# A change to a kernel

A Trainium2 kernel in Tile. Each change is traced through the code before it is run; then its result is given, and at the end why.

## The inputs

The reference program's inputs, by name, type and shape:

~~~text
x: float32 [1, 384, 192, 192]
L0_conv_w_qkv: float32 [1152, 384]
L0_conv_b_qkv: float32 [1152]
L0_conv_w_dw: float32 [1152, 1, 3, 3]
L0_conv_b_dw: float32 [1152]
L0_conv_w_proj: float32 [384, 384]
L0_conv_b_proj: float32 [384]
L0_conv_temperature: float32 [8, 1, 1]
L0_conv_a1: float32 [1]
L0_conv_a2: float32 [1]
L0_conv_a3: float32 [1]
L0_conv_a4: float32 [1]
L1_conv_w0: float32 [384, 1, 13, 13]
L1_conv_w1: float32 [384, 1, 5, 5]
L1_conv_w2: float32 [384, 1, 7, 7]
L1_conv_w3: float32 [384, 1, 5, 5]
L1_conv_w4: float32 [384, 1, 3, 3]
L1_conv_w5: float32 [384, 1, 3, 3]
L1_conv_w6: float32 [384, 1, 3, 3]
L1_conv_bn0: float32 [4, 384]
L1_conv_bn1: float32 [4, 384]
L1_conv_bn2: float32 [4, 384]
L1_conv_bn3: float32 [4, 384]
L1_conv_bn4: float32 [4, 384]
L1_conv_bn5: float32 [4, 384]
L1_conv_bn6: float32 [4, 384]
~~~

## The kernel

This version passes the check below. Parts that the changes do not touch are left out, as marked.

~~~python
from contextlib import ExitStack
import concourse.bass as bass
import concourse.tile as tile
from concourse import mybir
from concourse._compat import with_exitstack
F32 = mybir.dt.float32
AF = mybir.ActivationFunctionType
ALU = mybir.AluOpType
AX = mybir.AxisListType
PSUM = bass.MemoryType.PSUM
DRAM = bass.MemoryType.DRAM
P = 128
C = 384
NJ = C // P
H = W = 192
HW = H * W
HS = WS = 96
NG = 32
HEADS = 8
CH = C // HEADS
NPR = HEADS // 2
KEEP = (CH // 2, CH * 2 // 3, CH * 3 // 4, CH * 4 // 5)
BRANCHES = ((5, 1), (7, 1), (5, 2), (3, 3), (3, 4), (3, 5))
K0 = 13
PAD = K0 // 2
NS = 112
UQ = 4
MR = H // UQ
BR, BC = 8, 16
NT, NBQ = H // BR, W // BC
# ... lines 31 to 34 left out
ME = MR // NE
TE = NT // NE
WP = W + 16
ZS = 24 * BC
AV_BLOCKS = [
# ... lines 40 to 50 left out
def tile_attn_then_large_kernel_conv(ctx: ExitStack, tc: tile.TileContext, a: dict, out: bass.AP):
    nc = tc.nc
    x = a["x"]
    const = ctx.enter_context(tc.tile_pool(name="const", bufs=1))
    dram = ctx.enter_context(tc.tile_pool(name="dram", bufs=1, space=DRAM))
    sums = dram.tile([C, HS * WS], F32, name="sums")
    pds = [dram.tile([2, P, HS // 2 * WS], F32, name=f"pd{j}") for j in range(NJ)]
    zds = [dram.tile([P, UQ * 32, ZS], F32, name=f"zd{j}") for j in range(NJ)]
    KX = BC - 1 + K0 + 32 - K0
    wfd = dram.tile([C, KX * K0], F32, name="wfd")
    ident = const.tile([P, P], F32, name="ident")
# ... lines 62 to 67 left out
    def rsqrt(pool, v, eps, name, least=None):
        shape = list(v.shape)
        ve = pool.tile(shape, F32, name=f"{name}_ve")
        if least is None:
            nc.vector.tensor_scalar(ve, v, eps, None, ALU.add)
        else:
            nc.vector.tensor_scalar(ve, v, least, None, ALU.max)
        sd = pool.tile(shape, F32, name=f"{name}_sd")
        nc.scalar.activation(sd, ve, AF.Sqrt)
        r = pool.tile(shape, F32, name=f"{name}_r")
        nc.vector.reciprocal(r, sd)
        t = pool.tile(shape, F32, name=f"{name}_t")
        nc.vector.tensor_mul(t, r, r)
        nc.vector.tensor_mul(t, t, ve)
        nc.vector.tensor_scalar(t, t, -0.5, 1.5, ALU.mult, ALU.add)
        nc.vector.tensor_mul(r, r, t)
        return r
    def group_stats(pool, psum, mv, name):
        ps = psum.tile([NG, 1], F32, tag="gs", name=f"{name}_ps")
# ... lines 87 to 92 left out
        pb = psum.tile([P, NJ, 1], F32, tag="gs", name=f"{name}_pb")
# ... lines 94 to 101 left out
        pv = psum.tile([NG, 1], F32, tag="gs", name=f"{name}_pv")
# ... lines 103 to 107 left out
        sb = pool.tile([NG, 2], F32, name=f"{name}_sb")
# ... lines 109 to 112 left out
        pc = psum.tile([P, NJ, 2], F32, tag="gs", name=f"{name}_pc")
# ... lines 114 to 122 left out
    gn0 = const.tile([P, NJ, 2], F32, name="gn0")
    mv0 = const.tile([P, NJ, 2], F32, name="mv0")
    with (
        tc.tile_pool(name="s1", bufs=1) as s1,
        tc.tile_pool(name="sx", bufs=4) as sx,
        tc.tile_pool(name="s_ps", bufs=2, space=PSUM) as s_ps,
    ):
        stats = s1.tile([P, NJ, HW // 512, 6], F32, name="stats")
        FB = 4608
        for j in range(NJ):
            for b in range(HW // FB):
                xt = sx.tile([P, FB], F32, name=f"xs_{j}_{b}", tag="xs")
# ... lines 135 to 142 left out
        scale = rsqrt(s1, bn[:, :, 3, :], 1e-5, "bn")
        nc.vector.tensor_mul(scale, scale, bn[:, :, 0, :])
        sh = s1.tile([P, NJ, 7], F32, name="sh")
        nc.vector.tensor_mul(sh, bn[:, :, 2, :], scale)
        nc.vector.tensor_sub(sh, bn[:, :, 1, :], sh)
        nc.vector.tensor_reduce(shift, sh, AX.X, ALU.add)
        wf = s1.tile([P, NJ, KX, K0], F32, name="wf")
        nc.gpsimd.memset(wf, 0.0)
        wbs = []
        for i, (k, _) in enumerate(((K0, 1),) + BRANCHES):
# ... lines 153 to 156 left out
            wbs.append(wb)
        c0 = BC - 1
        for j in range(NJ):
            nc.vector.tensor_scalar(wf[:, j, c0 : c0 + K0, :], wbs[0][:, j], scale[:, j, 0:1], None, ALU.mult)
            for i, (k, r) in enumerate(BRANCHES):
                o = PAD - r * (k - 1) // 2
                n = r * (k - 1) + 1
                zv = wf[:, j, c0 + o : c0 + o + n : r, o : o + n : r]
                nc.vector.scalar_tensor_tensor(zv, wbs[i + 1][:, j], scale[:, j, i + 1 : i + 2], zv, ALU.mult, ALU.add)
        nc.gpsimd.dma_start(
            out=wfd.rearrange("(j p) s -> p j s", p=P), in_=wf.rearrange("p j x y -> p j (x y)")
        )
        for j in range(NJ):
            nc.vector.bn_aggr(mv0[:, j, :], stats[:, j].rearrange("p n s -> p (n s)"))
        nc.vector.tensor_copy(gn0, in_one(group_stats(s1, s_ps, mv0, "g0")))
    mv1 = const.tile([P, NJ, 2], F32, name="mv1")
    pre = const.tile([P, NJ, 2], F32, name="pre")
    bpj = const.tile([P, NJ], F32, name="bpj")
    quarter = const.tile([P, NJ], F32, name="quarter")
    ctx_z, ctx_bd, ctx_l1 = ExitStack(), ExitStack(), ExitStack()
    with ExitStack() as ctx_v:
        vpool = ctx_v.enter_context(tc.tile_pool(name="vpool", bufs=1))
        NM = 3 * NJ
# ... lines 180 to 515 stand in the diff
            tc.tile_pool(name="b1_ps", bufs=2, space=PSUM) as b1_ps,
        ):
            nc.sync.dma_start(out=bpj, in_=a["b_proj"])
            stats = b1.tile([P, NJ, NBB, 6], F32, name="stats_s")
            def load_sums(b):
                sm = bx.tile([P, NJ, NBK], F32, tag="sm", name=f"sm_{b}")
                nc.sync.dma_start(
                    out=sm, in_=sums[:, b * NBK : (b + 1) * NBK].rearrange("(j p) n -> p j n", p=P)
                )
                return sm
            with tc.manual_schedule():
                sms = [load_sums(b) for b in range(2)]
                for b in range(NBB):
                    if b + 2 < NBB:
                        sms.append(load_sums(b + 2))
                    pss = []
                    for i in range(NJ):
                        ps = b1_ps.tile([P, NBK], F32, tag=f"av{i}", name="av")
                        js = AV_BLOCKS[i]
                        for j in js:
                            nc.tensor.matmul(
                                ps,
                                lhsT=bd[:, j, i * P : (i + 1) * P],
                                rhs=v[:, j, b * RB : (b + 1) * RB, :].rearrange("p r w -> p (r w)"),
                                start=(j == js[0]),
                                stop=(j == js[-1]),
                            )
                        pss.append(ps)
# ... lines 544 to 547 left out
                    sm = sms.pop(0)
# ... lines 549 to 554 left out
            nc.vector.reciprocal(t, gn0[:, :, 0])
            nc.vector.tensor_scalar(quarter, t, 0.25, None, ALU.mult)
            nc.vector.tensor_mul(t, t, gn0[:, :, 1])
            nc.vector.tensor_sub(pre[:, :, 0], bpj, t)
            nc.vector.tensor_mul(t, mvs[:, :, 1], quarter)
            nc.vector.tensor_mul(t, t, quarter)
# ... lines 561 to 567 stand in the diff
        l1a = ctx_l1.enter_context(tc.tile_pool(name="l1a", bufs=1, side="right"))
        d1 = ctx_l1.enter_context(tc.tile_pool(name="d1", bufs=1, side="right"))
        d_ps = ctx_l1.enter_context(tc.tile_pool(name="d_ps", bufs=1, space=PSUM))
        l_ps = ctx_l1.enter_context(tc.tile_pool(name="l_ps", bufs=4, space=PSUM))
        par = l1.tile([P, KK, NJ, 2], F32, name="par")
        edge = l1.tile([P, 2, KK, NJ, 2], F32, name="edge")
        cb = l1.tile([P, C], F32, name="cb")
        xn, xp = [], []
        def patches(pool, i):
            t = pool.tile([P, ME + 1, WP], F32, name=f"xn{i}")
            nc.gpsimd.memset(t, 0.0)
            xn.append(t)
            t = pool.tile([P, CC, NQ, NBQ], F32, name=f"xp{i}")
            nc.gpsimd.memset(t, 0.0)
            xp.append(t)
        patches(l1, 0)
        mask = l1.tile([P, UQ, BC], F32, name="mask")
        nc.vector.tensor_copy(mask, ident.rearrange("p (u c) -> p u c", u=UQ)[:, :, PAD : PAD + BC])
        sdb = l1.tile([P, C], F32, name="sdb")
        inside = d1.tile([P, 2], F32, name="inside")
        nc.vector.tensor_reduce(inside[:, 0:1], ident.rearrange("p (a e) -> p e a", e=NE)[:, 1:NE], AX.XY, ALU.add)
# ... lines 589 to 591 left out
        idv = ident.rearrange("p (k c) -> p k c", c=CC)
        def derive(i, stats):
# ... lines 594 to 596 left out
            yield
            yield
# ... lines 599 to 607 left out
            js = range(max(0, i - 1), i + 1)
            for j in js:
# ... lines 610 to 614 left out
                ps = d_ps.tile([P, 2, P], F32, tag="gs", name=f"shp{j}")
# ... lines 616 to 632 left out
                        pp = d_ps.tile([P, KK, NJ * 2], F32, tag="gs", name="pp")
# ... lines 634 to 647 left out
        raws, ups, taps = {}, {}, {}
# ... lines 649 to 652 left out
        def load_rows(k):
# ... lines 654 to 659 left out
            j, kk = divmod(k, KK)
            pd = pds[j]
            for u in range(UQ):
                o = x.offset + k * CC * HW + (u - 2) * W
                rows = ME * UQ * W
# ... lines 665 to 686 left out
        def load_taps(k):
            wt = taps[k] = rotate("wt", k, [P, CC, ZS], 3)
            j, kk = divmod(k, KK)
# ... lines 690 to 701 left out
        def normalize1(k, i):
            j, kk = divmod(k, KK)
            raw, t = raws[k], xn[k % 2]
            m0, m1, pr = ((1, ME, par), (0, 1, edge[:, 0]), (ME, ME + 1, edge[:, 1]))[i]
            nc.scalar.activation(
# ... lines 707 to 709 left out
                bias=pr[:, kk, j, 1:2],
                scale=pr[:, kk, j, 0:1],
            )
        def arrange(k, n=ME):
            t, d = xn[k % 2], xp[k % 2]
            for s0, n in [(ME, 1)] + [(g, n) for g in range(0, ME, n)]:
                row = t[:, s0, :]
                at = d[:, :, 1 + s0, :]
# ... lines 718 to 726 left out
        def convolve(k, c, co):
            wt, d = taps[k], xp[k % 2]
            ps = l_ps.tile([P, NT, NBQ], F32, tag="conv", name="conv")
            for g in range(NGR):
                o = (NGR - 1 - g) * UQ * BC
                nc.tensor.matmul(
                    ps,
# ... lines 734 to 739 left out
            nc.scalar.activation(co[:, c], ps, AF.Identity, bias=cb[:, cc : cc + 1])
        def finish(k, co, lo):
            o = lo.tile([P, TE, 2, W], F32, tag="o", name=f"o_{k}")
            at, of = o[:, 0], co[:, :, 0, :]
            nc.vector.transpose(
                bass.AP(at.tensor, at.offset, [list(at.ap[0]), [2 * W, TE], [BC, NBQ], [W, 2], [1, BC]]),
                bass.AP(
                    of.tensor,
                    of.offset,
                    [list(of.ap[0]), [NBQ, TE], [1, NBQ], [NT * NBQ, CC], [TE * NBQ, NE]],
                ),
            )
            for u in range(UQ):
                nc.gpsimd.dma_start(
                    out=bass.AP(
                        out.tensor,
                        out.offset + k * CC * HW + 2 * u * W,
                        [[ME * UQ * W, CC * NE], [BR * W, TE], [1, 2 * W]],
                    ),
                    in_=o[u * 32 : (u + 1) * 32].rearrange("p t y w -> p t (y w)"),
                )
        running = []
        def advance():
            for g in list(running):
# ... lines 764 to 775 stand in the diff
                def load_sum(n):
                    i, b = divmod(n, NBB)
                    smj[n] = by.tile([P, NBK], F32, tag="smj", name=f"smj_{n}", bufs=5)
                    nc.sync.dma_start(out=smj[n], in_=sums[i * P : (i + 1) * P, b * NBK : (b + 1) * NBK])
                for n in range(4):
                    load_sum(n)
                for n in range(NJ * NBB):
                    i, b = divmod(n, NBB)
                    if n + 4 < NJ * NBB:
                        load_sum(n + 4)
                    if b == 0 and i > 0:
                        running.append(derive(i - 1, stats1))
                    advance()
                    ps = b2_ps.tile([P, NBK], F32, tag="pj", name="pj")
                    for j in range(NJ):
                        nc.tensor.matmul(
                            ps,
                            lhsT=wp[:, j, i * P : (i + 1) * P],
# ... lines 794 to 797 left out
                    pj = by.tile([P, 2, RB // 2, WS], F32, tag="pjs", name="pjs")
                    nc.scalar.activation(
                        pj.rearrange("p y r w -> p r y w"),
                        ps.rearrange("p (r y w) -> p r y w", y=2, w=WS),
                        AF.Identity,
                        bias=bpj[:, i : i + 1],
# ... lines 804 to 832 left out
    with (
        tc.tile_pool(name="l2", bufs=1) as l2,
        tc.tile_pool(name="more", bufs=1) as more,
        tc.tile_pool(name="lo", bufs=2) as lo,
    ):
        pools["more"] = more
        with tc.manual_schedule():
# ... lines 840 to 846 left out
            last = None
            for k in range(NK):
# ... lines 849 to 867 left out
                last = co
# ... lines 869 to 897 left out
    rows = np.zeros((NG, 2, NS), f)
# ... lines 899 to 911 left out
~~~

## The check

Each version is built for the chip and then run in the instruction-level simulator with its race detector on. The run must end, and the outputs must be finite and agree with the reference within bounds. A version can fail by a data race, a semaphore race, a deadlock, NaN or inf, wrong values, a read of memory that it has not written, or a refusal by the build. The simulator fills memory that was never written with NaN and refuses most reads of bytes that still belong to an earlier tile. Tile gives a tile its slot at its first write; tiles of one tag take their slots in the order in which the code first writes them, while other ready work may be reordered; a deadlock over slots is found when the kernel is built.

## Change 1, to the kernel above

~~~diff
--- before.py
+++ after.py
@@ -180,336 +180,403 @@
         R = 4
         NB = HS // R
         SR = 2
+        P2 = 2 * CH
+        NEG = -(2.0**127)
         v = vpool.tile([P, NJ, HS, WS], F32, name="v")
         ssq = vpool.tile([P, 2 * NJ, NB], F32, name="ssq")
-        with tc.tile_pool(name="gram", bufs=1, space=PSUM) as gps:
-            gram = gps.tile([2 * CH, NPR, 2 * CH], F32, name="gram")
-            with (
-                tc.tile_pool(name="a2", bufs=1) as a2,
-                tc.tile_pool(name="ax", bufs=4) as ax,
-                tc.tile_pool(name="aw", bufs=1) as aw,
-                tc.tile_pool(name="qkvps", bufs=2, space=PSUM) as qkvps,
-                tc.tile_pool(name="trps", bufs=2, space=PSUM) as trps,
-                tc.tile_pool(name="jps", bufs=1, space=PSUM) as jps,
-            ):
-                wq = a2.tile([P, NJ, 3 * C], F32, name="wq")
-                nc.sync.dma_start(out=wq, in_=a["wqkvT"].rearrange("(j p) o -> p j o", p=P))
-                bq = a2.tile([P, NM], F32, name="bq")
-                nc.scalar.dma_start(out=bq, in_=a["b_qkv"])
-                wd = a2.tile([P, NM, 9], F32, name="wd")
-                nc.scalar.dma_start(out=wd, in_=a["w_dw"].rearrange("(m p) t -> p m t", p=P))
-                bdw = a2.tile([P, NM], F32, name="bdw")
-                nc.scalar.dma_start(out=bdw, in_=a["b_dw"])
-                gap = a2.tile([P, 7 * BC], F32, name="gap")
-                nc.gpsimd.memset(gap, 0.0)
-                def clear(n):
-                    j, n = divmod(n, 2 * UQ)
-                    u, below = divmod(n, 2)
-                    o, k = ((4 + u + K0) * BC, 7 - u) if below else (0, 4 + u)
-                    zd = zds[j]
-                    nc.gpsimd.dma_start(
-                        out=bass.AP(
-                            zd.tensor, zd.offset + u * 32 * ZS + o, [[UQ * 32 * ZS, P], [ZS, 32], [1, k * BC]]
-                        ),
-                        in_=gap[:, : k * BC].unsqueeze(1).to_broadcast([P, 32, k * BC]),
+        ctx_a, ctx_qk = ExitStack(), ExitStack()
+        gps = ctx_a.enter_context(tc.tile_pool(name="gram", bufs=1, space=PSUM))
+        gram = gps.tile([2 * CH, NPR, 2 * CH], F32, name="gram")
+        a2 = ctx_a.enter_context(tc.tile_pool(name="a2", bufs=1))
+        ax = ctx_a.enter_context(tc.tile_pool(name="ax", bufs=4))
+        aw = ctx_a.enter_context(tc.tile_pool(name="aw", bufs=1))
+        qkvps = ctx_a.enter_context(tc.tile_pool(name="qkvps", bufs=2, space=PSUM))
+        a1 = ctx_qk.enter_context(tc.tile_pool(name="a1", bufs=1))
+        trps = ctx_qk.enter_context(tc.tile_pool(name="trps", bufs=2, space=PSUM))
+        jps = ctx_qk.enter_context(tc.tile_pool(name="jps", bufs=1, space=PSUM))
+        zp = ctx_z.enter_context(tc.tile_pool(name="zp", bufs=1, side="right"))
+        wqk = a1.tile([P, NJ, 2 * C], F32, name="wqk")
+        wv = a2.tile([P, NJ, C], F32, name="wv")
+        wqkv = a["wqkvT"].rearrange("(j p) o -> p j o", p=P)
+        nc.sync.dma_start(out=wqk, in_=wqkv[:, :, : 2 * C])
+        nc.sync.dma_start(out=wv, in_=wqkv[:, :, 2 * C :])
+        bq = a2.tile([P, NM], F32, name="bq")
+        nc.scalar.dma_start(out=bq, in_=a["b_qkv"])
+        wd = a2.tile([P, NM, 9], F32, name="wd")
+        nc.scalar.dma_start(out=wd, in_=a["w_dw"].rearrange("(m p) t -> p m t", p=P))
+        bdw = a2.tile([P, NM], F32, name="bdw")
+        nc.scalar.dma_start(out=bdw, in_=a["b_dw"])
+        gap = a2.tile([P, 7 * BC], F32, name="gap")
+        nc.gpsimd.memset(gap, 0.0)
+        def clear(n):
+            j, n = divmod(n, 2 * UQ)
+            u, below = divmod(n, 2)
+            o, k = ((4 + u + K0) * BC, 7 - u) if below else (0, 4 + u)
+            zd = zds[j]
+            nc.gpsimd.dma_start(
+                out=bass.AP(
+                    zd.tensor, zd.offset + u * 32 * ZS + o, [[UQ * 32 * ZS, P], [ZS, 32], [1, k * BC]]
+                ),
+                in_=gap[:, : k * BC].unsqueeze(1).to_broadcast([P, 32, k * BC]),
+            )
+        pool_t = []
+        for m in range(NM):
+            pt = (a1 if m < 2 * NJ else a2).tile([P, R + 2, WS + 2], F32, name=f"pooled{m}")
+            nc.gpsimd.memset(pt, 0.0)
+            pool_t.append(pt)
+        def rows(b):
+            k0 = 1 if b == 0 else 0
+            return k0, R - k0, R - k0 + (1 if b == NB - 1 else 0)
+        xts, accs = {}, {}
+        def load(B, sb):
+            row0 = (B % NB * R + sb * SR) * 2
+            xt = ax.tile([P, NJ, 2 * SR * W], F32, tag="xt", name=f"xt_{B}_{sb}")
+            nc.sync.dma_start(
+                out=xt,
+                in_=x[:, row0 * W : (row0 + 2 * SR) * W].rearrange("(j p) n -> p j n", p=P),
+            )
+            xts[B, sb] = xt
+        def normalize(B, sb, j):
+            xt = xts[B, sb]
+            nc.scalar.activation(xt[:, j], xt[:, j], AF.Identity, bias=gn0[:, j, 1:2], scale=gn0[:, j, 0:1])
+        def add_up(B, sb, j):
+            if (sb * NJ + j < 4) != (B < NB):
+                return
+            xv = xts[B, sb][:, j].rearrange("p (r y w x) -> p r y w x", r=SR, y=2, x=2)
+            t = aw.tile([P, SR, WS], F32, tag="sum", name="sum", bufs=2)
+            nc.gpsimd.tensor_add(t, xv[:, :, 0, :, 0], xv[:, :, 0, :, 1])
+            nc.gpsimd.tensor_add(t, t, xv[:, :, 1, :, 0])
+            nc.gpsimd.tensor_add(t, t, xv[:, :, 1, :, 1])
+            o = (B % NB * R + sb * SR) * WS
+            nc.gpsimd.dma_start(
+                out=sums[j * P : (j + 1) * P, o : o + SR * WS], in_=t.rearrange("p r w -> p (r w)")
+            )
+        def project(B, m, sb):
+            ps = qkvps.tile([P, SR, 512], F32, tag="qkv", name="qkv")
+            xt = xts[B, sb]
+            wq, mm = (wqk, m) if m < 2 * NJ else (wv, m - 2 * NJ)
+            for r in range(SR):
+                for j in range(NJ):
+                    nc.tensor.matmul(
+                        ps[:, r, : 2 * W],
+                        lhsT=wq[:, j, mm * P : (mm + 1) * P],
+                        rhs=xt[:, j, r * 2 * W : (r + 1) * 2 * W],
+                        start=(j == 0),
+                        stop=(j == NJ - 1),
                     )
-                pool_t = []
-                for m in range(NM):
-                    pt = a2.tile([P, R + 2, WS + 2], F32, name=f"pooled{m}")
-                    nc.gpsimd.memset(pt, 0.0)
-                    pool_t.append(pt)
-                def rows(b):
-                    k0 = 1 if b == 0 else 0
-                    return k0, R - k0, R - k0 + (1 if b == NB - 1 else 0)
-                xts, accs = {}, {}
-                def load(b, sb):
-                    row0 = (b * R + sb * SR) * 2
-                    xt = ax.tile([P, NJ, 2 * SR * W], F32, tag="xt", name=f"xt_{b}_{sb}")
-                    nc.sync.dma_start(
-                        out=xt,
-                        in_=x[:, row0 * W : (row0 + 2 * SR) * W].rearrange("(j p) n -> p j n", p=P),
+            return ps
+        def pool(m, sb, ps):
+            mx = aw.tile([P, SR, WS], F32, tag="mx", name="mx", bufs=2)
+            nc.vector.tensor_reduce(
+                mx,
+                ps[:, :, : 2 * W].rearrange("p r (y w x) -> p r w y x", y=2, x=2),
+                AX.XY,
+                ALU.max,
+            )
+            k = 2 + sb * SR
+            nc.scalar.activation(
+                pool_t[m][:, k : k + SR, 1 : 1 + WS], mx, AF.Identity, bias=bq[:, m : m + 1]
+            )
+        def begin(b, m):
+            k0, n, na = rows(b)
+            if m >= 2 * NJ:
+                o = b * R - 1 + k0
+                acc = v[:, m - 2 * NJ, o : o + na, :]
+            else:
+                acc = a1.tile([P, R + 1, WS], F32, name=f"acc_{b}_{m}", tag="acc", bufs=7)
+            accs[b, m] = acc
+            nc.scalar.activation(
+                acc[:, :na],
+                pool_t[m][:, k0 + 1 : k0 + 1 + na, 1 : 1 + WS],
+                AF.Identity,
+                bias=bdw[:, m : m + 1],
+                scale=wd[:, m, 4:5],
+            )
+        def taps(b, m, half):
+            k0, n, na = rows(b)
+            acc = accs[b, m]
+            for t in ((0, 1, 2, 3), (5, 6, 7, 8))[half]:
+                dy, dx = divmod(t, 3)
+                nt = na if dy < 2 else n
+                nc.vector.scalar_tensor_tensor(
+                    acc[:, :nt],
+                    pool_t[m][:, k0 + dy : k0 + dy + nt, dx : dx + WS],
+                    wd[:, m, t : t + 1],
+                    acc[:, :nt],
+                    ALU.mult,
+                    ALU.add,
+                )
+        def end(b, m):
+            if m < 2 * NJ:
+                na = rows(b)[2]
+                junk = jps.tile([P, R + 1, WS], F32, name=f"junk_{b}_{m}", tag="junk")
+                nc.scalar.activation(
+                    junk[:, :na], accs[b, m][:, :na], AF.Square, accum_out=ssq[:, m, b : b + 1]
+                )
+            if b < NB - 1:
+                pt = pool_t[m]
+                nc.scalar.copy(pt[:, 0:2, 1 : 1 + WS], pt[:, R : R + 2, 1 : 1 + WS])
+        def turn(b, i):
+            n = min(P, rows(b)[2] * WS - i * P)
+            qk = []
+            for s in range(2):
+                ps = trps.tile([P, C], F32, tag="tr", name="tr")
+                for j in range(NJ):
+                    acc = accs[b, s * NJ + j].rearrange("p r w -> p (r w)")
+                    nc.tensor.transpose(ps[:n, j * P : (j + 1) * P], acc[:, i * P : i * P + n], ident)
+                t = a1.tile([P, C], F32, tag=f"qk{s}", name=f"qk{s}")
+                nc.scalar.copy(t[:n], ps[:n])
+                qk.append(t)
+            return qk, n, (b, i) == (0, 0), (b, i) == (NB - 1, chunks(NB - 1) - 1)
+        def chunks(b):
+            return -(-rows(b)[2] * WS // P)
+        def add_gram(qk, n, first, last):
+            for pr in range(NPR):
+                cols = slice(pr * 2 * CH, (pr + 1) * 2 * CH)
+                nc.tensor.matmul(
+                    gram[:, pr, :],
+                    lhsT=qk[0][:n, cols],
+                    rhs=qk[1][:n, cols],
+                    start=(first and pr == 0),
+                    stop=(last and pr == NPR - 1),
+                    skip_group_check=True,
+                )
+        def strip(n):
+            j, q = divmod(n, NB // NJ)
+            ZQ = 32 * NJ // NB
+            c0 = q * ZQ
+            if q == 0:
+                wfj[0] = zp.tile([P, KX, K0], F32, name=f"wf{j}", tag="wf")
+                nc.sync.dma_start(
+                    out=wfj[0].rearrange("p x y -> p (x y)"), in_=wfd[j * P : (j + 1) * P, :]
+                )
+            src, zd = wfj[0], zds[j]
+            z = zp.tile([P, ZQ, K0 * BC], F32, name=f"z_{n}", tag="z")
+            nc.gpsimd.tensor_copy(
+                z.rearrange("p a (r x) -> p a r x", x=BC),
+                bass.AP(
+                    src.tensor,
+                    src.offset + (BC - 1 + c0) * K0 + K0 - 1,
+                    [list(src.ap[0]), [K0, ZQ], [-1, K0], [-K0, BC]],
+                ),
+            )
+            for u in range(UQ):
+                nc.gpsimd.dma_start(
+                    out=bass.AP(
+                        zd.tensor,
+                        zd.offset + (u * 32 + c0) * ZS + (4 + u) * BC,
+                        [[UQ * 32 * ZS, P], [ZS, ZQ], [1, K0 * BC]],
+                    ),
+                    in_=z,
+                )
+        wfj = [None]
+        def attend(c1, c_ps):
+            half = c1.tile([P2, 2], F32, name="half")
+            nc.sync.dma_start(out=half, in_=a["half"])
+            shid = c1.tile([P, 3 * P], F32, name="shid")
+            nc.sync.dma_start(out=shid, in_=a["shid"])
+            temp = c1.tile([P2, NPR], F32, name="temp")
+            tm = a["temperature"]
+            for s in range(2):
+                nc.sync.dma_start(
+                    out=temp[s * CH : (s + 1) * CH, :],
+                    in_=bass.AP(tm.tensor, tm.offset + s * NPR, [[0, CH], [1, NPR]]),
+                )
+            gain = c1.tile([P2, len(KEEP)], F32, name="gain")
+            nc.sync.dma_start(
+                out=gain, in_=bass.AP(a["gain"].tensor, a["gain"].offset, [[0, P2], [1, len(KEEP)]])
+            )
+            wide = c1.tile([P2, NPR, C], F32, name="wide")
+            nc.gpsimd.memset(wide, 0.0)
+            some = [c1.tile([P2, NPR, 8], F32, name=f"some{n}") for n in range(2)]
+            for t in some:
+                nc.gpsimd.memset(t, NEG)
+            yield
+            ss = c1.tile([P, 2 * NJ], F32, name="ss")
+            nc.vector.tensor_reduce(ss, ssq, AX.X, ALU.add)
+            nc.vector.tensor_scalar(ss, ss, 1e-24, None, ALU.max)
+            yield
+            rn = c1.tile([P, 2 * NJ], F32, name="rn")
+            nc.scalar.activation(rn, ss, AF.Sqrt)
+            yield
+            nc.vector.reciprocal(rn, rn)
+            t = c1.tile([P, 2 * NJ], F32, name="rnt")
+            nc.vector.tensor_mul(t, rn, rn)
+            nc.vector.tensor_mul(t, t, ss)
+            yield
+            nc.vector.tensor_scalar(t, t, -0.5, 1.5, ALU.mult, ALU.add)
+            nc.vector.tensor_mul(rn, rn, t)
+            yield
+            rb = c1.tile([P, NJ, P2], F32, name="rb")
+            nc.vector.tensor_copy(rb, rn[:, NJ:].unsqueeze(2).to_broadcast([P, NJ, P2]))
+            yield
+            yield
+            rkp = c_ps.tile([P2, C], F32, name="rkp", tag="att")
+            for j in range(NJ):
+                nc.tensor.matmul(rkp[:, j * P : (j + 1) * P], lhsT=rb[:, j], rhs=ident, start=True, stop=True)
+            rqp = c_ps.tile([P2, NPR], F32, name="rqp", tag="att")
+            for pr in range(NPR):
+                js = [j for j in range(NJ) if abs(P2 * pr - P * j) < P]
+                for j in js:
+                    o = P + P2 * pr - P * j
+                    nc.tensor.matmul(
+                        rqp[:, pr : pr + 1],
+                        lhsT=shid[:, o : o + P2],
+                        rhs=rn[:, j : j + 1],
+                        start=(j == js[0]),
+                        stop=(j == js[-1]),
                     )
-                    xts[b, sb] = xt
-                def normalize(b, sb, j):
-                    xt = xts[b, sb]
-                    nc.scalar.activation(xt[:, j], xt[:, j], AF.Identity, bias=gn0[:, j, 1:2], scale=gn0[:, j, 0:1])
-                def add_up(b, sb, j):
-                    xv = xts[b, sb][:, j].rearrange("p (r y w x) -> p r y w x", r=SR, y=2, x=2)
-                    t = aw.tile([P, SR, WS], F32, tag="sum", name="sum", bufs=2)
-                    nc.gpsimd.tensor_add(t, xv[:, :, 0, :, 0], xv[:, :, 0, :, 1])
-                    nc.gpsimd.tensor_add(t, t, xv[:, :, 1, :, 0])
-                    nc.gpsimd.tensor_add(t, t, xv[:, :, 1, :, 1])
-                    o = (b * R + sb * SR) * WS
-                    nc.gpsimd.dma_start(
-                        out=sums[j * P : (j + 1) * P, o : o + SR * WS], in_=t.rearrange("p r w -> p (r w)")
+            rk = c1.tile([P2, NPR, P2], F32, name="rk")
+            nc.scalar.copy(rk.rearrange("p a b -> p (a b)"), rkp)
+            yield
+            rqt = c1.tile([P2, NPR], F32, name="rqt")
+            nc.vector.tensor_copy(rqt, rqp)
+            gs = c1.tile([P2, NPR, P2], F32, name="gs")
+            nc.vector.tensor_mul(gs, gram, rk)
+            yield
+            s = c1.tile([P2, NPR, CH], F32, name="s")
+            nc.vector.tensor_scalar(s, gs[:, :, 0:CH], half[:, 0:1], None, ALU.mult)
+            nc.vector.scalar_tensor_tensor(s, gs[:, :, CH:P2], half[:, 1:2], s, ALU.mult, ALU.add)
+            yield
+            bc = [P2, NPR, CH]
+            nc.vector.tensor_mul(s, s, rqt.unsqueeze(2).to_broadcast(bc))
+            nc.vector.tensor_mul(s, s, temp.unsqueeze(2).to_broadcast(bc))
+            yield
+            mx = c1.tile([P2, NPR], F32, name="mxs")
+            nc.vector.tensor_reduce(mx, s, AX.X, ALU.max)
+            e = c1.tile([P2, NPR, CH], F32, name="e")
+            nc.vector.tensor_sub(e, s, mx.unsqueeze(2).to_broadcast(bc))
+            nc.scalar.activation(e, e, AF.Exp)
+            yield
+            at = c1.tile([P2, NPR, CH], F32, name="at")
+            def soft(i, left):
+                me = c1.tile([P2, NPR, CH], F32, name=f"me{i}")
+                nc.vector.scalar_tensor_tensor(me, left, NEG, e, ALU.is_equal, ALU.mult)
+                zs = c1.tile([P2, NPR], F32, name=f"zs{i}")
+                nc.vector.tensor_reduce(zs, me, AX.X, ALU.add)
+                nc.vector.reciprocal(zs, zs)
+                yield
+                nc.vector.tensor_scalar(zs, zs, gain[:, i : i + 1], None, ALU.mult)
+                zb = zs.unsqueeze(2).to_broadcast(bc)
+                if i == 0:
+                    nc.vector.tensor_mul(at, me, zb)
+                else:
+                    nc.vector.tensor_mul(me, me, zb)
+                    nc.vector.tensor_add(at, at, me)
+                yield
+            left, taken = s, 0
+            top = c1.tile([P2, NPR, 8], F32, name="top")
+            for i, kk in enumerate(KEEP):
+                while taken < kk:
+                    n = min(8, kk - taken)
+                    rest = c1.tile([P2, NPR, CH], F32, name=f"left{i}_{taken}")
+                    for pr in range(NPR):
+                        nc.vector.max(top[:, pr], left[:, pr])
+                        which = top
+                        if n < 8:
+                            which = some[i % 2]
+                            nc.vector.tensor_copy(which[:, pr, :n], top[:, pr, :n])
+                        nc.vector.match_replace(rest[:, pr], which[:, pr], left[:, pr], NEG)
+                        yield
+                    left, taken = rest, taken + n
+                yield from soft(i, left)
+            for pr in range(NPR):
+                for h in range(2):
+                    o = pr * P2 + h * CH
+                    nc.vector.tensor_scalar(wide[:, pr, o : o + CH], at[:, pr, :], half[:, h : h + 1], None, ALU.mult)
+                yield
+            yield
+            for j in range(NJ):
+                bp = c_ps.tile([P, C], F32, name=f"bdp{j}", tag="att")
+                for pr in range(NPR):
+                    nc.tensor.matmul(
+                        bp[:, pr * P2 : (pr + 1) * P2],
+                        lhsT=wide[:, pr, j * P : (j + 1) * P],
+                        rhs=ident[:P2, :P2],
+                        start=True,
+                        stop=True,
                     )
-                def project(b, m, sb):
-                    ps = qkvps.tile([P, SR, 512], F32, tag="qkv", name="qkv")
-                    xt = xts[b, sb]
-                    for r in range(SR):
-                        for j in range(NJ):
-                            nc.tensor.matmul(
-                                ps[:, r, : 2 * W],
-                                lhsT=wq[:, j, m * P : (m + 1) * P],
-                                rhs=xt[:, j, r * 2 * W : (r + 1) * 2 * W],
-                                start=(j == 0),
-                                stop=(j == NJ - 1),
-                            )
-                    return ps
-                def pool(b, m, sb, ps):
-                    mx = aw.tile([P, SR, WS], F32, tag="mx", name="mx", bufs=2)
-                    nc.vector.tensor_reduce(
-                        mx,
-                        ps[:, :, : 2 * W].rearrange("p r (y w x) -> p r w y x", y=2, x=2),
-                        AX.XY,
-                        ALU.max,
-                    )
-                    k = 2 + sb * SR
-                    nc.scalar.activation(
-                        pool_t[m][:, k : k + SR, 1 : 1 + WS], mx, AF.Identity, bias=bq[:, m : m + 1]
-                    )
-                def begin(b, m):
-                    k0, n, na = rows(b)
-                    if m >= 2 * NJ:
-                        o = b * R - 1 + k0
-                        acc = v[:, m - 2 * NJ, o : o + na, :]
-                    else:
-                        acc = aw.tile([P, R + 1, WS], F32, name=f"acc_{b}_{m}", tag="acc", bufs=7)
-                    accs[b, m] = acc
-                    nc.scalar.activation(
-                        acc[:, :na],
-                        pool_t[m][:, k0 + 1 : k0 + 1 + na, 1 : 1 + WS],
-                        AF.Identity,
-                        bias=bdw[:, m : m + 1],
-                        scale=wd[:, m, 4:5],
-                    )
-                def taps(b, m, half):
-                    k0, n, na = rows(b)
-                    acc = accs[b, m]
-                    for t in ((0, 1, 2, 3), (5, 6, 7, 8))[half]:
-                        dy, dx = divmod(t, 3)
-                        nt = na if dy < 2 else n
-                        nc.vector.scalar_tensor_tensor(
-                            acc[:, :nt],
-                            pool_t[m][:, k0 + dy : k0 + dy + nt, dx : dx + WS],
-                            wd[:, m, t : t + 1],
-                            acc[:, :nt],
-                            ALU.mult,
-                            ALU.add,
-                        )
-                def end(b, m):
-                    if m < 2 * NJ:
-                        na = rows(b)[2]
-                        junk = jps.tile([P, R + 1, WS], F32, name=f"junk_{b}_{m}", tag="junk")
-                        nc.scalar.activation(
-                            junk[:, :na], accs[b, m][:, :na], AF.Square, accum_out=ssq[:, m, b : b + 1]
-                        )
-                    if b < NB - 1:
-                        pt = pool_t[m]
-                        nc.scalar.copy(pt[:, 0:2, 1 : 1 + WS], pt[:, R : R + 2, 1 : 1 + WS])
-                def turn(b, i):
-                    n = min(P, rows(b)[2] * WS - i * P)
-                    qk = []
-                    for s in range(2):
-                        ps = trps.tile([P, C], F32, tag="tr", name="tr")
-                        for j in range(NJ):
-                            acc = accs[b, s * NJ + j].rearrange("p r w -> p (r w)")
-                            nc.tensor.transpose(ps[:n, j * P : (j + 1) * P], acc[:, i * P : i * P + n], ident)
-                        t = aw.tile([P, C], F32, tag=f"qk{s}", name=f"qk{s}")
-                        nc.scalar.copy(t[:n], ps[:n])
-                        qk.append(t)
-                    return qk, n, (b, i) == (0, 0), (b, i) == (NB - 1, chunks(NB - 1) - 1)
-                def chunks(b):
-                    return -(-rows(b)[2] * WS // P)
-                def add_gram(qk, n, first, last):
-                    for pr in range(NPR):
-                        cols = slice(pr * 2 * CH, (pr + 1) * 2 * CH)
-                        nc.tensor.matmul(
-                            gram[:, pr, :],
-                            lhsT=qk[0][:n, cols],
-                            rhs=qk[1][:n, cols],
-                            start=(first and pr == 0),
-                            stop=(last and pr == NPR - 1),
-                            skip_group_check=True,
-                        )
-                NU = 2 * NM
-                late = {}
-                def at(step, f, *args):
-                    late.setdefault(step, []).append((f, args))
-                turned = []
-                def turn_next(b, i):
-                    turned.append(turn(b, i))
-                def gram_next():
-                    add_gram(*turned.pop(0))
-                with tc.manual_schedule():
-                    for b in range(2):
-                        for sb in range(2):
-                            load(b, sb)
-                    for sb in range(2):
-                        for j in range(NJ):
-                            normalize(0, sb, j)
-                            add_up(0, sb, j)
-                    for s in range(NB * NU):
-                        b, u = divmod(s, NU)
-                        m, sb = divmod(u, 2)
-                        if u == 0 and 1 <= b < NB - 1:
-                            for i in range(2):
-                                load(b + 1, i)
-                        for f, args in late.pop(s, ()):
-                            f(*args)
-                        pool(b, m, sb, project(b, m, sb))
-                        if u == 4 and b < NJ * 2 * UQ:
-                            clear(b)
-                        if 9 <= u < 15 and b + 1 < NB:
-                            normalize(b + 1, *divmod(u - 9, NJ))
-                            at(s + 1, add_up, b + 1, *divmod(u - 9, NJ))
-                        if sb == 1:
-                            at(s + 1, begin, b, m)
-                            for half in range(2):
-                                at(s + 2 + half, taps, b, m, half)
-                            at(s + 4, end, b, m)
-                            if m == 2 * NJ - 1:
-                                for i in range(chunks(b)):
-                                    at(s + 4 + 2 * i, turn_next, b, i)
-                                    at(s + 5 + 2 * i, gram_next)
-                    for s in sorted(late):
-                        for f, args in late[s]:
-                            f(*args)
-            zp = ctx_z.enter_context(tc.tile_pool(name="zp", bufs=1, side="right"))
-            wf = zp.tile([P, NJ, KX, K0], F32, name="wf")
-            nc.sync.dma_start(
-                out=wf.rearrange("p j x y -> p j (x y)"), in_=wfd.rearrange("(j p) s -> p j s", p=P)
-            )
-            ZQ = 8
-            for j in range(NJ):
-                for c0 in range(0, 32, ZQ):
-                    src, zd = wf[:, j], zds[j]
-                    z = zp.tile([P, ZQ, K0 * BC], F32, name=f"z_{j}_{c0}", tag="z", bufs=3)
-                    nc.gpsimd.tensor_copy(
-                        z.rearrange("p a (r x) -> p a r x", x=BC),
-                        bass.AP(
-                            src.tensor,
-                            src.offset + (BC - 1 + c0) * K0 + K0 - 1,
-                            [list(src.ap[0]), [K0, ZQ], [-1, K0], [-K0, BC]],
-                        ),
-                    )
-                    for u in range(UQ):
-                        nc.gpsimd.dma_start(
-                            out=bass.AP(
-                                zd.tensor,
-                                zd.offset + (u * 32 + c0) * ZS + (4 + u) * BC,
-                                [[UQ * 32 * ZS, P], [ZS, ZQ], [1, K0 * BC]],
-                            ),
-                            in_=z,
-                        )
-            P2 = 2 * CH
-            bdp = ctx_bd.enter_context(tc.tile_pool(name="bdp", bufs=1))
-            bd = bdp.tile([P, NJ, C], F32, name="bd")
-            with (
-                tc.tile_pool(name="c1", bufs=1) as c1,
-                tc.tile_pool(name="c2", bufs=2) as c2,
-                tc.tile_pool(name="c_ps", bufs=1, space=PSUM) as c_ps,
-            ):
-                half = c1.tile([P2, 2], F32, name="half")
-                nc.sync.dma_start(out=half, in_=a["half"])
-                shid = c1.tile([P, 3 * P], F32, name="shid")
-                nc.sync.dma_start(out=shid, in_=a["shid"])
-                lower = c1.tile([P2, CH, CH], F32, name="lower")
-                nc.sync.dma_start(
-                    out=lower.rearrange("p a b -> p (a b)"),
-                    in_=bass.AP(a["lower"].tensor, a["lower"].offset, [[0, P2], [1, CH * CH]]),
-                )
-                temp = c1.tile([P2, NPR], F32, name="temp")
-                tm = a["temperature"]
-                for s in range(2):
-                    nc.scalar.dma_start(
-                        out=temp[s * CH : (s + 1) * CH, :],
-                        in_=bass.AP(tm.tensor, tm.offset + s * NPR, [[0, CH], [1, NPR]]),
-                    )
-                gain = c1.tile([P2, len(KEEP)], F32, name="gain")
-                nc.scalar.dma_start(
-                    out=gain, in_=bass.AP(a["gain"].tensor, a["gain"].offset, [[0, P2], [1, len(KEEP)]])
-                )
-                ss = c1.tile([P, 2 * NJ], F32, name="ss")
-                nc.vector.tensor_reduce(ss, ssq, AX.X, ALU.add)
-                rn = rsqrt(c1, ss, 0.0, "rn", least=1e-24)
-                rkp = c_ps.tile([P2, C], F32, name="rkp")
+                yield
+                nc.scalar.copy(bd[:, j, :], bp)
+                yield
+        late = {}
+        def at(step, f, *args):
+            late.setdefault(step, []).append((f, args))
+        turned = []
+        def turn_next(b, i):
+            turned.append(turn(b, i))
+        def gram_next():
+            add_gram(*turned.pop(0))
+        attention = []
+        def begin_attention():
+            nonlocal bd
+            order.close()
+            ctx_qk.close()
+            ctx_z.close()
+            bd = ctx_bd.enter_context(tc.tile_pool(name="bdp", bufs=1, side="right")).tile([P, NJ, C], F32, name="bd")
+            c1 = ctx_qk.enter_context(tc.tile_pool(name="c1", bufs=1))
+            c_ps = ctx_qk.enter_context(tc.tile_pool(name="c_ps", bufs=2, space=PSUM))
+            attention.append(attend(c1, c_ps))
+            order.enter_context(tc.manual_schedule())
+        bd = None
+        order = ExitStack()
+        steps = [
+            (B, u, (2 * NJ if B >= NB else 0) + u // 2, u % 2)
+            for B in range(2 * NB)
+            for u in range(2 * NJ if B >= NB else 4 * NJ)
+        ]
+        with order:
+            order.enter_context(tc.manual_schedule())
+            for B in range(2):
+                for sb in range(2):
+                    load(B, sb)
+            for sb in range(2):
                 for j in range(NJ):
-                    rb = c2.tile([P, P2], F32, tag="rb", name=f"rb{j}")
-                    nc.vector.tensor_copy(rb, rn[:, NJ + j : NJ + j + 1].to_broadcast([P, P2]))
-                    nc.tensor.matmul(rkp[:, j * P : (j + 1) * P], lhsT=rb, rhs=ident, start=True, stop=True)
-                rqt = c1.tile([P2, NPR], F32, name="rqt")
-                for pr in range(NPR):
-                    rqp = c_ps.tile([P2, 1], F32, name=f"rqp{pr}", tag="rqp", bufs=2)
-                    js = [j for j in range(NJ) if abs(P2 * pr - P * j) < P]
-                    for j in js:
-                        o = P + P2 * pr - P * j
-                        nc.tensor.matmul(
-                            rqp, lhsT=shid[:, o : o + P2], rhs=rn[:, j : j + 1], start=(j == js[0]), stop=(j == js[-1])
-                        )
-                    nc.vector.tensor_copy(rqt[:, pr : pr + 1], rqp)
-                rk = c1.tile([P2, NPR, P2], F32, name="rk")
-                nc.vector.tensor_copy(rk.rearrange("p a b -> p (a b)"), rkp)
-                gs = c1.tile([P2, NPR, P2], F32, name="gs")
-                nc.vector.tensor_mul(gs, gram, rk)
-                s = c1.tile([P2, NPR, CH], F32, name="s")
-                nc.vector.tensor_scalar(s, gs[:, :, 0:CH], half[:, 0:1], None, ALU.mult)
-                nc.vector.scalar_tensor_tensor(s, gs[:, :, CH:P2], half[:, 1:2], s, ALU.mult, ALU.add)
-                bc = [P2, NPR, CH]
-                nc.vector.tensor_mul(s, s, rqt.unsqueeze(2).to_broadcast(bc))
-                nc.vector.tensor_mul(s, s, temp.unsqueeze(2).to_broadcast(bc))
-                rank = c1.tile([P2, NPR, CH], F32, name="rank")
-                for pr in range(NPR):
-                    si = s[:, pr, :].unsqueeze(1).to_broadcast([P2, CH, CH])
-                    sj = s[:, pr, :].unsqueeze(2).to_broadcast([P2, CH, CH])
-                    t0 = c2.tile([P2, CH, CH], F32, tag="t0", name=f"t0_{pr}")
-                    t1 = c2.tile([P2, CH, CH], F32, tag="t1", name=f"t1_{pr}")
-                    nc.vector.tensor_tensor(t0, si, sj, ALU.is_equal)
-                    nc.vector.tensor_mul(t0, t0, lower)
-                    nc.vector.tensor_tensor(t1, si, sj, ALU.is_gt)
-                    nc.vector.tensor_add(t0, t0, t1)
-                    nc.vector.tensor_reduce(rank[:, pr, :], t0, AX.X, ALU.add)
-                mx = c1.tile([P2, NPR], F32, name="mxs")
-                nc.vector.tensor_reduce(mx, s, AX.X, ALU.max)
-                e = c1.tile([P2, NPR, CH], F32, name="e")
-                nc.vector.tensor_sub(e, s, mx.unsqueeze(2).to_broadcast(bc))
-                nc.scalar.activation(e, e, AF.Exp)
-                at = c1.tile([P2, NPR, CH], F32, name="at")
-                for i, kk in enumerate(KEEP):
-                    me = c2.tile([P2, NPR, CH], F32, tag="me", name=f"me{i}")
-                    nc.vector.scalar_tensor_tensor(me, rank, float(kk), e, ALU.is_lt, ALU.mult)
-                    zs = c2.tile([P2, NPR], F32, tag="zs", name=f"zs{i}")
-                    nc.vector.tensor_reduce(zs, me, AX.X, ALU.add)
-                    nc.vector.reciprocal(zs, zs)
-                    nc.vector.tensor_scalar(zs, zs, gain[:, i : i + 1], None, ALU.mult)
-                    zb = zs.unsqueeze(2).to_broadcast(bc)
-                    if i == 0:
-                        nc.vector.tensor_mul(at, me, zb)
-                    else:
-                        nc.vector.tensor_mul(me, me, zb)
-                        nc.vector.tensor_add(at, at, me)
-                wide = c1.tile([P2, NPR, C], F32, name="wide")
-                nc.gpsimd.memset(wide, 0.0)
-                for pr in range(NPR):
+                    normalize(0, sb, j)
+                    add_up(0, sb, j)
+            for s, (B, u, m, sb) in enumerate(steps):
+                b = B % NB
+                if u == 0 and 1 <= B < 2 * NB - 1:
+                    for i in range(2):
+                        load(B + 1, i)
+                for f, args in late.pop(s, ()):
+                    f(*args)
+                if attention:
+                    next(attention[0], None)
+                pool(m, sb, project(B, m, sb))
+                if B < NB and u == 4:
+                    clear(b)
+                if B < NB and u == 6:
+                    strip(b)
+                if B + 1 < 2 * NB:
+                    ahead = (u - 6,) if B < NB else (2 * u - 6, 2 * u - 5)
+                    for n in ahead:
+                        if 0 <= n < 2 * NJ:
+                            normalize(B + 1, *divmod(n, NJ))
+                            at(s + 1, add_up, B + 1, *divmod(n, NJ))
+                if sb == 1:
+                    at(s + 1, begin, b, m)
                     for h in range(2):
-                        o = pr * P2 + h * CH
-                        nc.vector.tensor_scalar(
-                            wide[:, pr, o : o + CH], at[:, pr, :], half[:, h : h + 1], None, ALU.mult
-                        )
-                for j in range(NJ):
-                    bp = c_ps.tile([P, C], F32, name=f"bdp{j}", tag="bdp", bufs=2)
-                    for pr in range(NPR):
-                        nc.tensor.matmul(
-                            bp[:, pr * P2 : (pr + 1) * P2],
-                            lhsT=wide[:, pr, j * P : (j + 1) * P],
-                            rhs=ident[:P2, :P2],
-                            start=True,
-                            stop=True,
-                        )
-                    nc.vector.tensor_copy(bd[:, j, :], bp)
+                        at(s + 2 + h, taps, b, m, h)
+                    at(s + 4, end, b, m)
+                    if m == 2 * NJ - 1:
+                        for i in range(chunks(b)):
+                            at(s + 4 + 2 * i, turn_next, b, i)
+                            at(s + 5 + 2 * i, gram_next)
+                        if b == NB - 1:
+                            at(s + 5 + 2 * i, begin_attention)
+            for s in sorted(late):
+                for f, args in late[s]:
+                    f(*args)
+            assert next(attention[0], attention) is attention
+        ctx_qk.close()
+        ctx_a.close()
         RB = 4
         NBK = RB * WS
         NBB = HS // RB
+        b2 = ctx_v.enter_context(tc.tile_pool(name="b2", bufs=1))
+        wp = b2.tile([P, NJ, C], F32, name="wp")
+        nc.sync.dma_start(out=wp, in_=a["wprojT"].rearrange("(j p) o -> p j o", p=P))
         with (
             tc.tile_pool(name="b1", bufs=1) as b1,
             tc.tile_pool(name="bx", bufs=3) as bx,
@@ -561,7 +628,6 @@
             nc.vector.tensor_sub(pre[:, :, 1], mv0[:, :, 1], t)
             nc.vector.memset(mv1, 1.0)
         ctx_bd.close()
-        ctx_z.close()
         NK = C // CC
         KK = P // CC
         l1 = ctx_l1.enter_context(tc.tile_pool(name="l1", bufs=1, side="right"))
@@ -764,12 +830,9 @@
                 if next(g, running) is running:
                     running.remove(g)
         with (
-            tc.tile_pool(name="b2", bufs=1) as b2,
             tc.tile_pool(name="by", bufs=3) as by,
             tc.tile_pool(name="b2_ps", bufs=3, space=PSUM) as b2_ps,
         ):
-            wp = b2.tile([P, NJ, C], F32, name="wp")
-            nc.sync.dma_start(out=wp, in_=a["wprojT"].rearrange("(j p) o -> p j o", p=P))
             stats1 = l1.tile([P, NJ, NBB, 6], F32, name="stats_t")
             with tc.manual_schedule():
                 smj = {}
~~~

### Trace

1. Hunks in order.
 - Head of the attention part: adds `P2` and `NEG`. Pools now come from `ctx_a` (gram, a2, ax, aw, qkvps) and `ctx_qk` (a1, trps, jps), with `zp` opened on the right side.
 - Weights: `wq` becomes `wqk` and `wv`. `pool_t` is split between a1 and a2.
 - Loops: one pass over 18 half-steps per block becomes two passes. B = 0..23 does q and k in 12 steps per block, and B = 24..47 does v in 6 steps per block. `add_up` is shared between the passes. Tag `acc` moves to a1 and keeps `bufs=7`.
 - `strip(n)` builds zds in 24 pieces inside the first pass.
 - `attend` is a generator that uses `max` and `match_replace` instead of ranks. `begin_attention` closes and opens pools between two manual schedules.
 - Later hunks: `wp` is loaded earlier, in pool b2, and `ctx_z.close()` moves.

2. PSUM banks. `gram` is 4·96·4 = 1536 B, one bank. `qkv` is 2·512·4 = 4096 B, two banks, times 2 gives 4. `tr` is 1536 B, times 2 gives 2. `junk` is 5·96·4 = 1920 B, 1 bank. The sum is 8 of 8. After `begin_attention` it is 1 + 4 + 2 = 7. Both totals fit.

3. Step numbers. NB = 96/4 = 24. In the first pass s = 12B + u, m = u//2 and sb = u%2. In block 0, m = 5 with sb = 1 falls at s = 11. `rows(0)` gives k0 = 1, n = 3, na = 3, so `chunks(0)` = ceil(288/128) = 3. Other middle blocks have na = 4, and 384/128 = 3. For b = 23, na = 5, and 480/128 gives 4.

4. Is `attend` started only after the last gram update? For b = 23 the closing step is s = 287. Turns stand at 291, 293, 295 and 297, and `gram_next` at 292 to 298. After the loop i = 3, so `at(s + 5 + 2 * i, begin_attention)` is step 298, appended behind the gram call in the same list. The a1, trps and jps users are all written before `ctx_qk.close()`. This closes.

5. Is the generator exhausted? The yields are 12 up to `Exp`, 4 per `while` trip over 6 trips (24), 2 per `soft` over 4 calls (8), 4 for `wide`, 1 more, and 6 for `bd`. That is 55. Steps 299 to 431 give 133 calls, so the assertion at the end holds.

6. Do the top-k rounds take the right counts? KEEP = 24, 32, 36, 38. Rounds take 8, 8, 8, then 8, then n = 4 with `some[0]`, then n = 2 with `some[1]`. The tail entries of `some` remain NEG from the memset, and replacing NEG with NEG changes nothing. The `is_equal` test then keeps exactly the taken elements. -(2^127) is exact in fp32. The Trainium skill does not give operand order for `match_replace`; nothing printed contradicts the use.

7. Are all strips and sums covered? `strip` has ZQ = 32·3/24 = 4, and q = 0..7 covers c0 = 0..28. `clear(b)` runs for b = 0..23, which is NJ·2·UQ = 24 pieces. `add_up` keeps indices 0 to 3 in pass one and 4 and 5 in pass two, so all six parts of `sums` are written once per block.

8. Can the `acc` ring hold the tiles that are now live together? `begin(b, m)` is placed at s + 1, where s = 12b + 2m + 1.
 - Block 0 writes its first bytes of `acc` at steps 2, 4, 6, 8, 10 and 12: six slots.
 - `begin(1, 0)` is at 12 + 1 + 1 = 14, the seventh slot.
 - `begin(1, 1)` is at 15 + 1 = 16, the eighth tile. It must take the place of an `acc` of block 0.

9. When are block 0's tiles last read? `turn(0, i)` reads `accs[0, s * NJ + j]` for all six m in every call. The calls stand at 11 + 4 + 2i = 15, 17 and 19. So at step 16 every tile of block 0 still has transposes to come at 17 and 19, and `acc_1_0` is itself live. No slot is free before step 19.

10. Did the old schedule avoid this? There NU = 18, so turns of block 0 stood at 15, 17 and 19 too, but `begin(1, 0)` stood at 18 + 1 + 1 = 20, behind all of them. The six v half-step pairs gave that distance. The new first pass has no v steps, and nothing in the diff raises `bufs=7` or shortens the turns.

11. Could `begin(1, 1)` merely wait at run time? It is an `activation` on ScalarE under `tc.manual_schedule()`, whose name and use say that issue follows written order. It would wait for the TensorE transposes of step 19.
 - TensorE reaches those only after `gram_next` of step 18.
 - That one reads `qk0` and `qk1`, written by `nc.scalar.copy(t[:n], ps[:n])` of the turn at step 17.
 - That copy stands behind `begin(1, 1)` on ScalarE, whose queue is strict FIFO by the Trainium skill's TensorE page.
 
 ScalarE waits for TensorE and TensorE waits for ScalarE, so there is a cycle whatever the timing.

12. Is there a second route around it? On VectorE, `taps(1, 1, 0)` at step 17 reads the accumulator of the blocked `begin`, so the `pool` calls behind it stop as well. The `qkv` ring of two then stops `project`. Other engines offer no relief.

13. Remaining tags, briefly. `xt` has 4 slots; `load(B + 1, ·)` at u = 0 takes those of B − 1, whose `project` and `add_up` calls are already written, the last `add_up` at u = 0 of B. For pass one its `normalize` at u = 11 puts the `add_up` of B itself at u = 0, still not B + 1's slot. `qk0` and `qk1` have one slot, and gram follows each turn by one step. `z` and `wf` have one slot, and each next write merely waits for DMAs already issued. None adds a cycle.

14. Weighing. The attention arithmetic, pool order and PSUM count hold as traced. The `acc` ring does not: nine tiles would be live by step 18 (six of block 0, plus `acc_1_0`, `acc_1_1`, `acc_1_2`) against seven slots. It is met in the second block on every schedule that follows the written order. The only doubt is whether the builder may move `begin` behind the turns. The forecast is a deadlock over slots, found by the build.

Verdict before the run: it deadlocks (chance of passing: 7 in 100).

### Result

The version deadlocked.

~~~text
DeadlockException: Deadlock detected!
Tile xt_3_0_1051 (needed by I-1052, InstDMACopy from kernel.py::234) is waiting for a slot of tag 'xt' of pool 'ax' (bufs=4); all of that tag's slots are held by xt_1_0_525, xt_1_1_527, xt_2_0_768, xt_2_1_770.
Tile acc_1_1_858 (needed by I-859, InstActivation from kernel.py::288) is waiting for a slot of tag 'acc' of pool 'a1' (bufs=7); all of that tag's slots are held by acc_0_0_575, acc_0_1_605, acc_0_2_639, acc_0_3_692, acc_0_4_737, acc_0_5_776, acc_1_0_809.
If the tiles on a line above must be live at the same time, raise bufs= for their tag or give some of them another tag.
  line 971, in kernel: with tile.TileContext(nc) as tc:
~~~

## Trying a fix

Steps 8, 9 and 11 hold: `acc_1_1` finds the 7 slots held by `acc_0_0` to `acc_0_5` and `acc_1_0`. The `xt_3_0` line follows, since block 1's projections stall. Turns must precede step 16; two more `acc` slots would cost 3840 bytes of nearly full SBUF.

~~~diff
--- before.py
+++ after.py
@@ -562,6 +562,6 @@
                     if m == 2 * NJ - 1:
                         for i in range(chunks(b)):
-                            at(s + 4 + 2 * i, turn_next, b, i)
-                            at(s + 5 + 2 * i, gram_next)
+                            at(s + 3 + i, turn_next, b, i)
+                            at(s + 4 + i, gram_next)
                         if b == NB - 1:
                             at(s + 5 + 2 * i, begin_attention)
~~~

Block 0 turns at 14, 15 and 16, after its last `taps` and ahead of `begin(1, 1)` in step 16's list, so seven slots suffice. Each gram precedes the next turn's copies into `qk0` and `qk1`. Block 23 has four chunks, ending with a gram at 294, before `begin_attention` at 298. No space is added. The remaining risk is an attention fault that the deadlock hid. Chance of passing: 76 in 100.

The patched version passed the check.

The run confirms that seven `acc` slots suffice once the turns start one step earlier and stand one step apart; the patched version was not run on a chip. The patch cures the fault and gives up the turns' two-step spacing. "Turns must precede step 16" is false: the third turn is in step 16, ahead of `begin(1, 1)`. By the count of live tiles, nine slots would also break the cycle, but whether their 3840 more bytes per partition fit was not tried. "Nearly full SBUF" rests partly on left-out lines.

## Why change 1 failed

A tile gets its slot at its first write, in written order, and a slot is free only after the last use of the tile that held it. The first half comes from the check's description; the messages show the slots as still held. With delayed work placed by fixed step offsets, the ring must hold everything between those two points.

Before the change, 18 half-steps per block put `begin(1, 0)` at 20, behind all three turns of block 0, so seven slots were ample. The change took out the v steps and kept both the offsets and the ring.

On a chip. The build stops while the instructions are being ordered, so no program exists and nothing reaches a chip.

The trace in hindsight. Steps 8, 9 and 11 decided it, naming the very tile and the seven holders.

- Step 5 leaves one call out of its count: `begin_attention` runs in the `late` list of 298 and `next(attention[0], None)` follows in that same step, so there are 134.
- Step 10's "six v half-step pairs" is wrong: there are three pairs, six half-steps.
- Step 13's "the last `add_up` at u = 0 of B" is false for the tiles of B − 1: those calls come no later than u = 0 of B − 1. Its "each next write merely waits for DMAs already issued" is also false for `wf`: the next load of `wf` waits for the `nc.gpsimd.tensor_copy` reads of earlier strips. Those are written earlier too, so no cycle follows.

Step 11 rested on a guess about `tc.manual_schedule()` from its name and use. The result settles step 14's doubt: the builder did not move `begin` behind the turns. The attention arithmetic of step 6 was first tested by the patched version, whose outputs agreed with the reference within bounds.

To carry over. When steps are taken out of, or moved in, a manually ordered pipeline whose delayed work is placed by fixed step offsets, recount how many tiles of each tag are live at once between first write and last use, and compare that with `bufs`.
